# A change to a kernel

A Trainium2 kernel in raw Bass. Each change is traced through the code before it is run; then its result is given, and at the end why.

## The inputs

From the reference program:

~~~python
kernel_name = 'mk_gnn_preln_d2_gnn_r32_7ff68d'
~~~

The reference program's inputs, by name, type and shape:

~~~text
x: float32 [256, 512]
src: int32 [4352]
dst: int32 [4352]
L0_gnn_W: float32 [512, 512]
L0_gnn_b: float32 [512]
L0_gnn_diffusion_weights: float32 [4]
L1_gnn_W1: float32 [512, 2048]
L1_gnn_b1: float32 [2048]
L1_gnn_W2: float32 [2048, 512]
L1_gnn_b2: float32 [512]
~~~

## The kernel

This version passes the check below. Parts that the changes do not touch are left out, as marked.

~~~python
from contextlib import ExitStack
import concourse.bass as bass
from concourse import mybir
F32 = mybir.dt.float32
F32R = mybir.dt.float32r
BF16 = mybir.dt.bfloat16
I32 = mybir.dt.int32
ALU = mybir.AluOpType
ACT = mybir.ActivationFunctionType
AX = mybir.AxisListType
P = 128
EPS = 1e-5
NORM_FLOOR = 1e-12
GROUP = 64
TINY = 1e-30
def gnn_block(nc, x, src, dst, w, b, dw, w1, b1, w2, b2, out):
    N, D = x.shape
    E = src.shape[0]
    H = w1.shape[1]
    NT = N // P
    DT = D // P
    HT = H // P
    ET = E // P
    NG = D // GROUP
    UNIT = DT * D
    UPM = H // D
    PER = D // P
    PAIRS = ET // 2
    assert ET % 2 == 0 and NT == 2
    ONEHOTS = 4
    GROUPS = [2] * ((PAIRS - 3) // 2) + [1] * (PAIRS - (PAIRS - 3) // 2 * 2)
    HALF = D // 2
    ZR = 3
    WARM_START = 18
    WARM_NORM = 24, 8
    UNITS = 1 + 2 * UPM
    RAW = 3
    SLOTS = UNITS - 2
    slot = [u if u < SLOTS else u - SLOTS for u in range(UNITS)]
    with ExitStack() as ctx:
        def sb(name, shape, dt=F32):
            return ctx.enter_context(nc.sbuf_tensor(name, shape, dt))
        def sem(name):
            return ctx.enter_context(nc.semaphore(name))
# ... lines 45 to 48 left out
        work = sb("work", [P, NT, D])
        temp = sb("temp", [P, NT, D])
        feat_hi = sb("feat_hi", [P, DT, N], F32R)
        feat_lo = sb("feat_lo", [P, DT, N], F32R)
        node_hi = sb("node_hi", [P, NT, D], F32R)
        node_lo = sb("node_lo", [P, NT, D], F32R)
# ... lines 55 to 59 left out
        m_t = sb("m_t", [P, NT, N], F32R)
        s_adj = sb("s_adj", [P, NT, N], F32R)
        poly_hi = sb("poly_hi", [P, NT, N], F32R)
        poly_lo = sb("poly_lo", [P, NT, N], F32R)
        b_hi = sb("b_hi", [P, NT, N], F32R)
        b_lo = sb("b_lo", [P, NT, N], F32R)
        column = sb("column", [P, N, 2], BF16)
        row = sb("row", [P, NT])
        ones_r = sb("ones_r", [P, P], F32R)
        eye = sb("eye", [P, NT, N])
        ident_b = sb("ident_b", [P, P], BF16)
        filler = ones_r[:].bitcast(BF16)
        wi_hi = sb("wi_hi", [P, 3, P], F32R)
        wi_lo = sb("wi_lo", [P, 3, P], F32R)
        edge_i = sb("edge_i", [P, 2, ET], I32)
        edge_b = sb("edge_b", [P, PAIRS, 2, 2], BF16)
        ready = sb("ready", [P, 1])
        diag_r = sb("diag_r", [P, NT, N], F32R)
        bias0 = temp[0:1, 0, :]
        bias0_hi = b_hi[0:1].rearrange("p t n -> p (t n)")
        bias0_lo = b_lo[0:1].rearrange("p t n -> p (t n)")
        deg_root_hi = diag_r[0:1, 0, :]
        deg_root_lo = s_adj[0:1, 0, :]
        bias2 = sb("bias2", [1, D])
        bias2_hi = poly_hi[0:1].rearrange("p t n -> p (t n)")
        bias2_lo = poly_lo[0:1].rearrange("p t n -> p (t n)")
        bias1_rows = sb("bias1_rows", [HT, P])
        bias1 = sb("bias1", [P, HT])
        dw_sb = sb("dw_sb", [P, 4])
# ... lines 89 to 97 left out
            sb(n, [P, NT]) for n in ("var_eps2", "rstd2", "scale2", "shift2"))
        row_sum = sb("row_sum", [P, NT])
        r_inv = sb("r_inv", [P, NT])
        r_w3, r_w3_lo = (sb(n, [P, NT]) for n in ("r_w3", "r_w3_lo"))
        r_w3_hi = sb("r_w3_hi", [P, NT], F32R)
        deg = sb("deg", [P, NT])
        dinv = sb("dinv", [P, NT])
        dinv_eye = work[:, 1, 0:N].rearrange("p (t n) -> p t n", n=P)
# ... lines 106 to 111 left out
        ps = [ctx.enter_context(nc.psum_tensor(f"bank{i}", [P, 512], F32)) for i in range(8)]
        ps_count = [ps[0], ps[1]]
        ps_h0t = [ps[2], ps[3]]
        ps_bias1 = ps[6][:, 0:HT]
        ps_q = [ps[4], ps[5]]
        ps_tr = [ps[6], ps[7]]
        ps_kp = [ps[2], ps[3]]
        ps_b = [ps[6], ps[7]]
        ps_deg = [ps[2][:, 384:386], ps[3][:, 384:386]]
        ps_dinv = ps[2][:, 0:N]
        ps_bq = [ps[0], ps[1]]
        ps_agg = [ps[0], ps[1], ps[2], ps[3]]
        ps_z = [ps[6], ps[7], ps[0]]
        V_PARTS = [(0, slice(0, D), ps[2]), (1, slice(0, HALF), ps[3]), (1, slice(HALF, D), ps[1])]
        ps_out = [ps[4], ps[5]]
        halves = [slice(k * HALF, (k + 1) * HALF) for k in range(2)]
        ps_deg_root = ps[5][0:1, 0:N]
        ident = eye[:, 0, 0:P]
        w_eye = temp[:, 1, 0:3 * P].rearrange("p (k n) -> p k n", n=P)
        edges_in, dw_in, bias0_in, bias1_in, bias2_in = (
            sem(n) for n in ("edges_in", "dw_in", "bias0_in", "bias1_in", "bias2_in"))
        x_in = [sem(f"x_in{t}") for t in range(NT)]
        unit_in = [sem(f"unit_in{u}") for u in range(UNITS)]
        stored = sem("stored")
        w_eye_done = sem("w_eye_done")
        iota_done, consts_done, rstd_done, dinv_done, rstd2_done, bias0_lo_done, bias2_lo_done = (
            sem(n) for n in ("iota_done", "consts_done", "rstd_done", "dinv_done", "rstd2_done", "bias0_lo_done",
                             "bias2_lo_done"))
# ... lines 140 to 143 left out
        table_ready = sem("table_ready")
        count_done = [sem(f"count_done{t}") for t in range(NT)]
        poly_hi_done = [sem(f"poly_hi_done{t}") for t in range(NT)]
        h0_done, bias0_hi_done, bias1_done, h0t_hi_done, wi_hi_done = (
            sem(n) for n in ("h0_done", "bias0_hi_done", "bias1_done", "h0t_hi_done", "wi_hi_done"))
        b_hi_done, q_hi_done, relu_done, dinv_row_done, deg_root_hi_done, bias2_hi_done = (
            sem(n) for n in ("b_hi_done", "q_hi_done", "relu_done", "dinv_row_done", "deg_root_hi_done",
                             "bias2_hi_done"))
# ... lines 152 to 154 left out
        ones_done, ident_done, m_t_done, r_hi_done, h1_norm_done = (
            sem(n) for n in ("ones_done", "ident_done", "m_t_done", "r_hi_done", "h1_norm_done"))
        eye_done, var_done, shift_done, onehot_done, h0t_lo_done, s_done, r_done = (
            sem(n) for n in ("eye_done", "var_done", "shift_done", "onehot_done", "h0t_lo_done", "s_done", "r_done"))
        wi_lo_done, poly_lo_done, b_lo_done, q_lo_done, deg_done, dinv_eye_done = (
            sem(n) for n in ("wi_lo_done", "poly_lo_done", "b_lo_done", "q_lo_done", "deg_done", "dinv_eye_done"))
        x1_done, var2_done, shift2_done, h1_lo_done, agg_done, diag_r_done = (
            sem(n) for n in ("x1_done", "var2_done", "shift2_done", "h1_lo_done", "agg_done", "diag_r_done"))
        z_hi_done, z_lo_done, v_lo_done, sum_done, scaled_done, deg_root_lo_done, dve_own = (
            sem(n) for n in ("z_hi_done", "z_lo_done", "v_lo_done", "sum_done", "scaled_done",
                             "deg_root_lo_done", "dve_own"))
        half_done = [sem(f"half_done{k}") for k in range(2)]
        agg_lo_done = sem("agg_lo_done")
        counted, h0t_ps_done, bias1_ps_done, tr_ps_done, kp_ps_done, b_ps_done, q_ps_done = (
            sem(n) for n in ("counted", "h0t_ps_done", "bias1_ps_done", "tr_ps_done", "kp_ps_done", "b_ps_done",
                             "q_ps_done"))
        deg_ps_done, dinv_ps_done, deg_root_ps_done, bq_ps_done, agg_ps_done, z_ps_done, z_used, v_ps_done, out_ps_done = (
            sem(n) for n in ("deg_ps_done", "dinv_ps_done", "deg_root_ps_done", "bq_ps_done", "agg_ps_done", "z_ps_done", "z_used",
# ... lines 173 to 178 left out
        def unit_dram(u):
            return w_rows if u == 0 else w1_rows[u - 1] if u <= UPM else w2_rows[u - 1 - UPM]
        def w_part(part, c):
            return part[:, slot[0], c, :]
        def w1_part(part, c, j):
            return part[:, slot[1 + j // PER], c, (j % PER) * P:(j % PER + 1) * P]
        def w2_part(part, j):
            return part[:, slot[1 + UPM + j // PER], j % PER, :]
        def work_feat(c):
            return work[:].rearrange("p t d -> p (t d)")[:, c * N:(c + 1) * N]
        def split_waits(eng, u, part_done):
            if u == UNITS - 2:
                eng.wait_ge(q_ps_done, NT)
            if u == UNITS - 1:
                eng.wait_ge(z_ps_done, PER)
        block = ctx.enter_context(nc.Block())
        @block.sync
        def _(sp):
# ... lines 197 to 199 left out
            for u in range(UNITS):
# ... lines 201 to 204 left out
                if u == RAW - 1:
                    sp.dma_start(bias1_rows[:], b1.rearrange("(j p) -> j p", p=P)).then_inc(bias1_in, 16)
                    sp.dma_start(bias2[:], b2.rearrange("(o k) -> o k", o=1)).then_inc(bias2_in, 16)
            for t in range(NT):
                for k, at in enumerate(halves):
                    sp.wait_ge(half_done[k], t + 1)
                    sp.dma_start(out_rows[t][:, at], work[:, t, at]).then_inc(stored, 16)
            sp.wait_ge(stored, 16 * NT * len(halves))
        @block.gpsimd
        def _(pool):
            nc.gpsimd.iota(column[:], [[1, N], [0, 2]], base=0, channel_multiplier=0,
                           allow_small_or_imprecise_dtypes=True).then_inc(iota_done, 1)
            nc.gpsimd.iota(row[:], [[P, NT]], base=0, channel_multiplier=1,
                           allow_small_or_imprecise_dtypes=True).then_inc(iota_done, 1)
            nc.gpsimd.memset(minus_half[:], -0.5).then_inc(consts_done, 1)
            nc.gpsimd.memset(tiny[:], TINY).then_inc(consts_done, 1)
            pool.wait_ge(dw_in, 16)
            pool.wait_ge(eye_done, NT)
            for k in range(3):
                nc.gpsimd.tensor_scalar(w_eye[:, k, :], ident, dw_sb[:, k:k + 1], 0.0, ALU.mult,
                                        ALU.add).then_inc(w_eye_done, 1)
            pool.wait_ge(bias0_hi_done, 1)
            nc.gpsimd.tensor_tensor(bias0_lo, bias0, bias0_hi.bitcast(F32),
                                    ALU.subtract).then_inc(bias0_lo_done, 1)
            pool.wait_ge(consts_done, 1)
            pool.wait_ge(var_done, 1)
            nc.gpsimd.tensor_tensor(rstd[:], var_eps[:], minus_half[:], ALU.pow).then_inc(rstd_done, 1)
            def split_lo(u, c):
                pool.wait_ge(hi_done[u], c + 1)
                split_waits(pool, u, lo_done)
                nc.gpsimd.tensor_tensor(wt_lo[:, slot[u], c, :], raw[:, u % RAW, c, :],
                                        wt_hi[:, slot[u], c, :].bitcast(F32), ALU.subtract).then_inc(lo_done[u], 1)
            pool.wait_ge(w_eye_done, 3)
            pool.wait_ge(wi_hi_done, 1)
            nc.gpsimd.tensor_tensor(wi_lo[:], w_eye, wi_hi[:].bitcast(F32), ALU.subtract).then_inc(wi_lo_done, 1)
            for c in range(DT):
                split_lo(0, c)
            for c in range(DT):
                split_lo(1, c)
            for c in range(DT):
                split_lo(2, c)
            pool.wait_ge(bias2_hi_done, 1)
            nc.gpsimd.tensor_tensor(bias2_lo, bias2[:], bias2_hi.bitcast(F32), ALU.subtract).then_inc(bias2_lo_done, 1)
            pool.wait_ge(deg_done, NT)
            nc.gpsimd.tensor_tensor(dinv[:], deg[:], minus_half[:], ALU.pow).then_inc(dinv_done, 1)
            pool.wait_ge(dinv_done, 1)
            nc.gpsimd.tensor_tensor(deg_root[:], deg[:], dinv[:], ALU.mult).then_inc(deg_root_done, 1)
            nc.gpsimd.tensor_scalar(floor_scale[:], dinv[:], 1.0 / NORM_FLOOR, 0.0, ALU.mult,
                                    ALU.add).then_inc(floor_scale_done, 1)
            for c in range(2):
                split_lo(3, c)
            pool.wait_ge(var2_done, 1)
            nc.gpsimd.tensor_tensor(rstd2[:], var_eps2[:], minus_half[:], ALU.pow).then_inc(rstd2_done, 1)
            for c in range(2, DT):
                split_lo(3, c)
            for c in range(2):
                split_lo(4, c)
# ... lines 262 to 268 left out
            for t in range(NT):
                pool.wait_ge(scaled_done, t + 1)
                nc.gpsimd.tensor_tensor(work[:, t, halves[0]], temp[:, t, halves[0]], x_sb[:, t, halves[0]],
                                        ALU.add).then_inc(half_done[0], 1)
        @block.scalar
        def _(act):
            act.dma_start(edge_i[:, 1, :], dst.rearrange("(p t) -> p t", t=ET)).then_inc(edges_in, 16)
            act.dma_start(dw_sb[:], dw.partition_broadcast(P)).then_inc(dw_in, 16)
            act.dma_start(bias0, b.rearrange("(o k) -> o k", o=1)).then_inc(bias0_in, 16)
            def split_hi(u, c):
                if c == 0:
                    act.wait_ge(unit_in[u], 16)
                    split_waits(act, u, hi_done)
                nc.scalar.activation(wt_hi[:, slot[u], c, :], raw[:, u % RAW, c, :], ACT.Copy).then_inc(hi_done[u], 1)
            act.wait_ge(ones_done, 1)
            nc.scalar.activation(ready[:], ones_r[:, 0:1].bitcast(F32), ACT.Sqrt).then_inc(table_ready, 1)
            act.wait_ge(bias0_in, 16)
            nc.scalar.activation(bias0_hi, bias0, ACT.Copy).then_inc(bias0_hi_done, 1)
            act.wait_ge(w_eye_done, 3)
            nc.scalar.activation(wi_hi[:], w_eye, ACT.Copy).then_inc(wi_hi_done, 1)
            act.wait_ge(shift_done, 1)
            for t in range(NT):
                nc.scalar.activation(work[:, t, :], x_sb[:, t, :], ACT.Relu, bias=shift[:, t:t + 1],
                                     scale=rstd[:, t:t + 1]).then_inc(h0_done, 1)
            for c in range(2):
                split_hi(0, c)
            for t in range(2):
                act.wait_ge(h0t_ps_done, t + 1)
                nc.scalar.activation(feat_hi[:, 2 * t:2 * t + 2, :], ps_h0t[t][:].rearrange("p (c n) -> p c n", n=N),
                                     ACT.Copy).then_inc(h0t_hi_done, 1)
                split_hi(0, 2 + t)
            for c in range(DT):
                split_hi(1, c)
            for c in range(2):
                split_hi(2, c)
            act.wait_ge(counted, PAIRS)
            nc.scalar.activation(count_b[:, 0, :], ps_count[0][:, 0:N], ACT.Copy).then_inc(count_done[0], 1)
            def q_hi(t):
                act.wait_ge(q_ps_done, t + 1)
                nc.scalar.activation(node_hi[:, t, :], ps_q[t][:], ACT.Copy).then_inc(q_hi_done, 1)
            act.wait_ge(r_hi_done, 1)
            nc.scalar.activation(poly_hi[:, 0, :], s_adj[:, 0, :].bitcast(F32), ACT.Copy,
                                 scale=r_w3_hi[:, 0:1].bitcast(F32)).then_inc(poly_hi_done[0], 1)
            q_hi(0)
            split_hi(2, 2)
            for t in range(NT):
                act.wait_ge(kp_ps_done, t + 1)
                nc.scalar.activation(poly_hi[:, t, :], ps_kp[t][:, 0:N], ACT.Copy,
                                     scale=r_inv[:, t:t + 1]).then_inc(poly_hi_done[t], 1)
            split_hi(2, 3)
            for t in range(NT):
                act.wait_ge(b_ps_done, t + 1)
                nc.scalar.activation(b_hi[:, t, :], ps_b[t][:, 0:N], ACT.Copy).then_inc(b_hi_done, 1)
            act.wait_ge(bias2_in, 16)
            nc.scalar.activation(bias2_hi, bias2[:], ACT.Copy).then_inc(bias2_hi_done, 1)
            q_hi(1)
            for c in range(2):
                split_hi(3, c)
            for t in range(NT):
                act.wait_ge(bq_ps_done, t + 1)
                nc.scalar.activation(temp[:, t, :], ps_bq[t][:], ACT.Relu, scale=r_inv[:, t:t + 1]).then_inc(relu_done, 1)
            act.wait_ge(dinv_ps_done, 1)
            nc.scalar.activation(dinv_row[:], ps_dinv, ACT.Copy).then_inc(dinv_row_done, 1)
            split_hi(3, 2)
            act.wait_ge(deg_root_ps_done, 1)
            nc.scalar.activation(deg_root_hi, ps_deg_root, ACT.Copy).then_inc(deg_root_hi_done, 1)
            act.wait_ge(bias1_ps_done, 1)
            nc.scalar.activation(bias1[:], ps_bias1, ACT.Copy).then_inc(bias1_done, 1)
            split_hi(3, 3)
            act.wait_ge(shift2_done, 1)
            nc.scalar.activation(node_hi[:, 0, :], x_sb[:, 0, :], ACT.Relu, bias=shift2[:, 0:1],
                                 scale=scale2[:, 0:1]).then_inc(h1_hi_done, 1)
            for t in range(1, NT):
                act.wait_ge(h1_norm_done, t)
                nc.scalar.activation(node_hi[:, t, :], temp[:, t, :], ACT.Relu).then_inc(h1_hi_done, 1)
            for c in range(2):
                split_hi(4, c)
# ... lines 346 to 379 left out
        def _(dve):
            own = [0]
            def mine(ins):
                own[0] += 1
                ins.then_inc(dve_own, 1)
                return own[0]
            def after(ins):
                dve.wait_ge(dve_own, mine(ins))
# ... lines 388 to 396 left out
            def onehot(g):
                q, n = sum(GROUPS[:g]), GROUPS[g]
                if q + n > ONEHOTS:
                    dve.wait_ge(counted, q + n - ONEHOTS)
                full = [P, 2 * n, N, 2]
                nc.vector.tensor_tensor(
                    onehots[:, q % ONEHOTS:q % ONEHOTS + n].rearrange("p q s v e -> p (q s) v e"),
                    edge_b[:, q:q + n].rearrange("p q s e -> p (q s) e").unsqueeze(2).broadcast_to(full),
                    column[:].unsqueeze(1).broadcast_to(full), ALU.is_equal).then_inc(onehot_done, n)
# ... lines 406 to 412 left out
            dve.wait_ge(dve_own, n_aggr)
            nc.vector.tensor_scalar(var_eps[:], mean_var[:, :, 1], EPS, None, ALU.add).then_inc(var_done, 1)
            onehot(1)
            dve.wait_ge(rstd_done, 1)
            nc.vector.scalar_tensor_tensor(out=shift[:], in0=mean_var[:, :, 0], scalar=-1.0, in1=rstd[:],
                                           op0=ALU.mult, op1=ALU.mult).then_inc(shift_done, 1)
            for g in range(2, len(GROUPS)):
                onehot(g)
            for k in range(2):
                dve.wait_ge(h0t_hi_done, k + 1)
                nc.vector.tensor_tensor(feat_lo[:, 2 * k:2 * k + 2, :], ps_h0t[k][:].rearrange("p (c n) -> p c n", n=N),
                                        feat_hi[:, 2 * k:2 * k + 2, :].bitcast(F32), ALU.subtract).then_inc(h0t_lo_done, 1)
            dve.wait_ge(counted, PAIRS)
            nc.vector.tensor_copy(count_b[:, 1, :], ps_count[1][:, 0:N]).then_inc(count_done[1], 1)
            for t in range(NT):
                dve.wait_ge(tr_ps_done, t + 1)
                nc.vector.scalar_tensor_tensor(out=s_adj[:, t, :], in0=ps_tr[t][:, 0:N], scalar=1.0,
                                               in1=eye[:, t, :], op0=ALU.min, op1=ALU.add,
                                               accum_out=row_sum[:, t:t + 1]).then_inc(s_done, 1)
            dve.wait_ge(s_done, NT)
            after(nc.vector.reciprocal(r_inv[:], row_sum[:]))
            nc.vector.tensor_scalar(r_w3_hi[:], r_inv[:], dw_sb[:, 3:4], None, ALU.mult).then_inc(r_hi_done, 1)
            n_w3 = mine(nc.vector.tensor_scalar(r_w3[:], r_inv[:], dw_sb[:, 3:4], None, ALU.mult))
            dve.wait_ge(r_hi_done, 1)
            nc.vector.tensor_scalar(poly_hi[:, 1, :], s_adj[:, 1, :].bitcast(F32), r_w3_hi[:, 1:2].bitcast(F32), None,
                                    ALU.mult).then_inc(poly_hi_done[1], 1)
            dve.wait_ge(dve_own, n_w3)
            after(nc.vector.tensor_tensor(r_w3_lo[:], r_w3[:], r_w3_hi[:].bitcast(F32), ALU.subtract))
            for t in range(NT):
                nc.vector.tensor_scalar(poly_lo[:, t, :], s_adj[:, t, :].bitcast(F32), r_w3_lo[:, t:t + 1], None,
                                        ALU.mult).then_inc(poly_lo_done, 1)
            for t in range(NT):
                nc.vector.tensor_scalar(diag_r[:, t, :], eye[:, t, :], row_sum[:, t:t + 1], None, ALU.mult).then_inc(diag_r_done, 1)
            def q_lo(t):
                dve.wait_ge(q_hi_done, t + 1)
                nc.vector.tensor_tensor(node_lo[:, t, :], ps_q[t][:], node_hi[:, t, :].bitcast(F32),
                                        ALU.subtract).then_inc(q_lo_done, 1)
            q_lo(0)
            for t in range(NT):
                dve.wait_ge(count_done[t], 1)
                nc.vector.tensor_tensor(m_t[:, t, :], ps_count[t][:, 0:N], eye[:, t, :], ALU.add).then_inc(m_t_done, 1)
            for t in range(NT):
                dve.wait_ge(poly_hi_done[t], 2)
                nc.vector.scalar_tensor_tensor(out=poly_lo[:, t, :], in0=ps_kp[t][:, 0:N], scalar=r_inv[:, t:t + 1],
                                               in1=poly_hi[:, t, :].bitcast(F32), op0=ALU.mult,
                                               op1=ALU.subtract).then_inc(poly_lo_done, 1)
            for t in range(NT):
                dve.wait_ge(b_hi_done, t + 1)
                nc.vector.tensor_tensor(b_lo[:, t, :], ps_b[t][:, 0:N], b_hi[:, t, :].bitcast(F32),
                                        ALU.subtract).then_inc(b_lo_done, 1)
            q_lo(1)
            for t in range(NT):
                dve.wait_ge(deg_ps_done, t + 1)
                nc.vector.tensor_copy(deg[:, t:t + 1], ps_deg[t][:, 0:1]).then_inc(deg_done, 1)
            for t in range(NT):
                dve.wait_ge(dinv_done, 1)
                nc.vector.tensor_scalar(dinv_eye[:, t, :], ident, dinv[:, t:t + 1], None, ALU.mult).then_inc(dinv_eye_done, 1)
            def x1(t):
                dve.wait_ge(relu_done, t + 1)
                nc.vector.tensor_tensor(x_sb[:, t, :], temp[:, t, :], x_sb[:, t, :], ALU.add).then_inc(x1_done, 1)
            def x1_stats(t):
                dve.wait_ge(x1_done, t + 1)
                return mine(nc.vector.bn_stats(stats2[:, t, :], x_sb[:, t, :]))
            def x1_norm(t):
                return nc.vector.tensor_scalar(temp[:, t, :], x_sb[:, t, :], mean_var2[:, t, 0:1],
                                               scale2[:, t:t + 1], ALU.subtract, ALU.mult)
            def h1_lo(t):
                dve.wait_ge(h1_hi_done, t + 1)
                for k in range(2):
                    at = slice(k * HALF, (k + 1) * HALF)
                    nc.vector.scalar_tensor_tensor(out=node_lo[:, t, at], in0=temp[:, t, at], scalar=0.0,
                                                   in1=node_hi[:, t, at].bitcast(F32), op0=ALU.max,
                                                   op1=ALU.subtract).then_inc(h1_lo_done, 1)
# ... lines 486 to 558 left out
        def _(pe):
            def product(bank, terms, done=None, start=True, stop=True, skip_group_check=False):
                for i, (stationary, moving) in enumerate(terms):
                    last = nc.tensor.matmul(bank, stationary, moving, start=start and i == 0,
                                            stop=stop and i == len(terms) - 1, skip_group_check=skip_group_check)
                if done is not None:
                    last.then_inc(done, 1)
            def q_terms(t):
                at = slice(t * P, (t + 1) * P)
                return ([(ones_r[0:1, :], bias0_hi), (ones_r[0:1, :], bias0_lo)]
                        + [(feat_hi[:, c, at], w_part(wt_hi, c)) for c in range(DT)]
                        + [(feat_hi[:, c, at], w_part(wt_lo, c)) for c in range(DT)]
                        + [(feat_lo[:, c, at], w_part(wt_hi, c)) for c in range(DT)])
            terms = [q_terms(t) for t in range(NT)]
            LAST = len(terms[0])
            def q_part(t, first, end):
                product(ps_q[t][:], terms[t][first:end], q_ps_done if end == LAST else None, start=first == 0,
                        stop=end == LAST)
            def keep_warm(bank, count):
                for _ in range(count):
                    nc.tensor.matmul(bank[:, 0:N], filler[:, 0:P], filler, start=True, stop=True)
            pe.wait_ge(ones_done, 1)
            keep_warm(ps_q[0], WARM_START)
            for q in range(PAIRS):
# ... lines 583 to 593 left out
                if q in (5, 7):
                    k = (q - 5) // 2
                    pe.wait_ge(h0_done, NT)
                    for c in (2 * k, 2 * k + 1):
                        for n in range(NT):
                            at = (c % 2) * N + n * P
                            last = nc.tensor.transpose(ps_h0t[k][:, at:at + P], work[:, n, c * P:(c + 1) * P], ident)
                    last.then_inc(h0t_ps_done, 1)
                if q in (11, 13):
                    k = (q - 11) // 2
                    pe.wait_ge(h0t_hi_done, k + 1)
                    pe.wait_ge(hi_done[0], 2 * k + 2)
                    q_part(0, 2 + 2 * k, 4 + 2 * k)
            q_part(1, 2, 4)
            for t in range(NT):
# ... lines 609 to 611 left out
                for s in range(NT):
                    pe.wait_ge(count_done[s], 1)
                    last = nc.tensor.matmul(ps_tr[t][:, s * P:(s + 1) * P], count_b[:, s, t * P:(t + 1) * P], ident_b[:],
                                            start=False, stop=s == NT - 1, skip_group_check=True)
                last.then_inc(tr_ps_done, 1)
            pe.wait_ge(lo_done[0], DT)
            q_part(0, 6, 10)
            pe.wait_ge(h0t_lo_done, 2)
            q_part(0, 10, LAST)
            def times_wi(banks, k, start):
                for m in range(NT):
                    for part in (wi_hi, wi_lo):
                        nc.tensor.matmul(banks[m][:, 0:N], part[:, k, :], s_adj[:, m, :], start=start and part is wi_hi,
                                         stop=False, skip_group_check=True)
            def times_poly(banks, before, done):
                for c in range(NT):
                    pe.wait_ge(poly_hi_done[c], before + 1)
                    pe.wait_ge(poly_lo_done, before * NT + c + 1)
                    for m in range(NT):
                        at = slice(m * P, (m + 1) * P)
                        for part in (poly_hi, poly_lo):
                            last = nc.tensor.matmul(banks[m][:, 0:N], s_adj[:, c, at], part[:, c, :], start=False,
                                                    stop=c == NT - 1 and part is poly_lo, skip_group_check=True)
                        if c == NT - 1:
                            last.then_inc(done, 1)
            pe.wait_ge(s_done, NT)
            pe.wait_ge(wi_lo_done, 1)
            times_wi(ps_kp, 2, True)
            times_wi(ps_b, 1, True)
            q_part(1, 4, 7)
            times_poly(ps_kp, 0, kp_ps_done)
            pe.wait_ge(diag_r_done, NT)
            for m in range(NT):
                for part in (wi_hi, wi_lo):
                    nc.tensor.matmul(ps_b[m][:, 0:N], part[:, 0, :], diag_r[:, m, :], start=False,
                                     stop=False, skip_group_check=True)
            q_part(1, 7, 10)
            times_poly(ps_b, 1, b_ps_done)
            q_part(1, 10, LAST)
            pe.wait_ge(m_t_done, NT)
            for t in range(NT):
                product(ps_deg[t], [(m_t[:, s, t * P:(t + 1) * P], ones_r[:, 0:2]) for s in range(NT)], deg_ps_done)
            for s in range(NT):
                pe.wait_ge(b_lo_done, s + 1)
                pe.wait_ge(q_lo_done, s + 1)
                for t in range(NT):
                    at = slice(t * P, (t + 1) * P)
                    product(ps_bq[t][:], [(l[:, s, at], r[:, s, :]) for l, r in
                                          ((b_hi, node_hi), (b_lo, node_hi), (b_hi, node_lo))],
                            bq_ps_done if s == NT - 1 else None, start=s == 0, stop=s == NT - 1)
            pe.wait_ge(dinv_eye_done, NT)
            for t in range(NT):
                last = nc.tensor.matmul(ps_dinv[:, t * P:(t + 1) * P], ones_r[:].bitcast(F32), dinv_eye[:, t, :],
                                        start=True, stop=True)
            last.then_inc(dinv_ps_done, 1)
            pe.wait_ge(deg_root_done, 1)
            for t in range(NT):
                last = nc.tensor.matmul(ps_deg_root[:, t * P:(t + 1) * P], deg_root[:, t:t + 1], ident, start=True,
                                        stop=True)
            last.then_inc(deg_root_ps_done, 1)
            pe.wait_ge(bias1_in, 16)
            nc.tensor.transpose(ps_bias1, bias1_rows[:], ident[0:HT, 0:HT]).then_inc(bias1_ps_done, 1)
            keep_warm(ps_z[1], WARM_NORM[0])
            pe.wait_ge(deg_root_lo_done, 1)
            pe.wait_ge(bias2_lo_done, 1)
            for k, cols in enumerate(halves):
                for t in range(NT):
# ... lines 679 to 691 left out
            def hidden_high(j, c):
                product(ps_z[j % ZR][:, 0:N], [(w1_part(part, c, j), feat_hi[:, c, :]) for part in (wt_hi, wt_lo)],
                        start=c == 0, stop=False)
            def hidden_low(j, c):
                product(ps_z[j % ZR][:, 0:N], [(w1_part(wt_hi, c, j), feat_lo[:, c, :])],
                        z_ps_done if c == DT - 1 else None, start=False, stop=c == DT - 1)
            def hidden(j):
                pe.wait_ge(lo_done[1 + j // PER], DT)
                pe.wait_ge(z_done, j - ZR + 1)
                for c in range(DT):
                    hidden_high(j, c)
                for c in range(DT):
                    hidden_low(j, c)
            def project(j, part, done=None):
                t, cols, bank = part
                pe.wait_ge(z_lo_done, j + 1)
                pe.wait_ge(lo_done[1 + UPM + j // PER], j % PER + 1)
                at = slice(t * P, (t + 1) * P)
                product(bank[:, 0:cols.stop - cols.start], [(l[:, j % ZR, at], w2_part(r, j)[:, cols])
                                     for l, r in ((z_hi, wt_hi), (z_lo, wt_hi), (z_hi, wt_lo))],
                        done, start=j == 0, stop=j == HT - 1)
# ... lines 713 to 722 left out
            LAG = 2
# ... lines 724 to 740 left out
_INS = ['x', 'src', 'dst', 'L0_gnn_W', 'L0_gnn_b', 'L0_gnn_diffusion_weights', 'L1_gnn_W1', 'L1_gnn_b1', 'L1_gnn_W2',
        'L1_gnn_b2']
def kernel(**inputs):
# ... lines 744 to 749 left out
    for name in _INS:
        a = _np.ascontiguousarray(inputs[name])
        arrays[f"in_{name}"] = a
        args.append(nc.dram_tensor(f"in_{name}", a.shape, _mybir.dt.from_np(a.dtype), kind="ExternalInput").ap())
    out = nc.dram_tensor("out", inputs['x'].shape, _mybir.dt.float32, kind="ExternalOutput").ap()
# ... lines 755 to 758 left out
~~~

## The check

Each version is built for the chip and then run in the instruction-level simulator with its race detector on. The run must end, and the outputs must be finite and agree with the reference within bounds. A version can fail by a data race, a semaphore race, a deadlock, NaN or inf, wrong values, a read of memory that it has not written, or a refusal by the build. The simulator fills memory that was never written with NaN and refuses most reads of bytes that still belong to an earlier tile.

## Change 1, to the kernel above

~~~diff
--- before.py
+++ after.py
@@ -61,6 +61,7 @@
         s_adj = sb("s_adj", [P, NT, N], F32R)
         poly_hi = sb("poly_hi", [P, NT, N], F32R)
         poly_lo = sb("poly_lo", [P, NT, N], F32R)
+        b_sum = sb("b_sum", [P, NT, N])
         b_hi = sb("b_hi", [P, NT, N], F32R)
         b_lo = sb("b_lo", [P, NT, N], F32R)
         column = sb("column", [P, N, 2], BF16)
@@ -69,16 +70,13 @@
         eye = sb("eye", [P, NT, N])
         ident_b = sb("ident_b", [P, P], BF16)
         filler = ones_r[:].bitcast(BF16)
-        wi_hi = sb("wi_hi", [P, 3, P], F32R)
-        wi_lo = sb("wi_lo", [P, 3, P], F32R)
         edge_i = sb("edge_i", [P, 2, ET], I32)
         edge_b = sb("edge_b", [P, PAIRS, 2, 2], BF16)
         ready = sb("ready", [P, 1])
-        diag_r = sb("diag_r", [P, NT, N], F32R)
         bias0 = temp[0:1, 0, :]
         bias0_hi = b_hi[0:1].rearrange("p t n -> p (t n)")
         bias0_lo = b_lo[0:1].rearrange("p t n -> p (t n)")
-        deg_root_hi = diag_r[0:1, 0, :]
+        deg_root_hi = s_adj[0:1, 1, :]
         deg_root_lo = s_adj[0:1, 0, :]
         bias2 = sb("bias2", [1, D])
         bias2_hi = poly_hi[0:1].rearrange("p t n -> p (t n)")
@@ -98,8 +96,10 @@
             sb(n, [P, NT]) for n in ("var_eps2", "rstd2", "scale2", "shift2"))
         row_sum = sb("row_sum", [P, NT])
         r_inv = sb("r_inv", [P, NT])
-        r_w3, r_w3_lo = (sb(n, [P, NT]) for n in ("r_w3", "r_w3_lo"))
-        r_w3_hi = sb("r_w3_hi", [P, NT], F32R)
+        r_hi = sb("r_hi", [P, NT], F32R)
+        r_lo = sb("r_lo", [P, NT])
+        r_w3 = sb("r_w3", [P, NT])
+        r_w0 = sb("r_w0", [P, NT])
         deg = sb("deg", [P, NT])
         dinv = sb("dinv", [P, NT])
         dinv_eye = work[:, 1, 0:N].rearrange("p (t n) -> p t n", n=P)
@@ -115,7 +115,7 @@
         ps_bias1 = ps[6][:, 0:HT]
         ps_q = [ps[4], ps[5]]
         ps_tr = [ps[6], ps[7]]
-        ps_kp = [ps[2], ps[3]]
+        ps_srs = [ps[2], ps[3]]
         ps_b = [ps[6], ps[7]]
         ps_deg = [ps[2][:, 384:386], ps[3][:, 384:386]]
         ps_dinv = ps[2][:, 0:N]
@@ -127,13 +127,12 @@
         halves = [slice(k * HALF, (k + 1) * HALF) for k in range(2)]
         ps_deg_root = ps[5][0:1, 0:N]
         ident = eye[:, 0, 0:P]
-        w_eye = temp[:, 1, 0:3 * P].rearrange("p (k n) -> p k n", n=P)
         edges_in, dw_in, bias0_in, bias1_in, bias2_in = (
             sem(n) for n in ("edges_in", "dw_in", "bias0_in", "bias1_in", "bias2_in"))
         x_in = [sem(f"x_in{t}") for t in range(NT)]
         unit_in = [sem(f"unit_in{u}") for u in range(UNITS)]
         stored = sem("stored")
-        w_eye_done = sem("w_eye_done")
+        r_w0_done, b_base_done = sem("r_w0_done"), sem("b_base_done")
         iota_done, consts_done, rstd_done, dinv_done, rstd2_done, bias0_lo_done, bias2_lo_done = (
             sem(n) for n in ("iota_done", "consts_done", "rstd_done", "dinv_done", "rstd2_done", "bias0_lo_done",
                              "bias2_lo_done"))
@@ -144,8 +143,8 @@
         table_ready = sem("table_ready")
         count_done = [sem(f"count_done{t}") for t in range(NT)]
         poly_hi_done = [sem(f"poly_hi_done{t}") for t in range(NT)]
-        h0_done, bias0_hi_done, bias1_done, h0t_hi_done, wi_hi_done = (
-            sem(n) for n in ("h0_done", "bias0_hi_done", "bias1_done", "h0t_hi_done", "wi_hi_done"))
+        h0_done, bias0_hi_done, bias1_done, h0t_hi_done = (
+            sem(n) for n in ("h0_done", "bias0_hi_done", "bias1_done", "h0t_hi_done"))
         b_hi_done, q_hi_done, relu_done, dinv_row_done, deg_root_hi_done, bias2_hi_done = (
             sem(n) for n in ("b_hi_done", "q_hi_done", "relu_done", "dinv_row_done", "deg_root_hi_done",
                              "bias2_hi_done"))
@@ -156,17 +155,17 @@
             sem(n) for n in ("ones_done", "ident_done", "m_t_done", "r_hi_done", "h1_norm_done"))
         eye_done, var_done, shift_done, onehot_done, h0t_lo_done, s_done, r_done = (
             sem(n) for n in ("eye_done", "var_done", "shift_done", "onehot_done", "h0t_lo_done", "s_done", "r_done"))
-        wi_lo_done, poly_lo_done, b_lo_done, q_lo_done, deg_done, dinv_eye_done = (
-            sem(n) for n in ("wi_lo_done", "poly_lo_done", "b_lo_done", "q_lo_done", "deg_done", "dinv_eye_done"))
-        x1_done, var2_done, shift2_done, h1_lo_done, agg_done, diag_r_done = (
-            sem(n) for n in ("x1_done", "var2_done", "shift2_done", "h1_lo_done", "agg_done", "diag_r_done"))
+        b_sum_done, poly_lo_done, b_lo_done, q_lo_done, deg_done, dinv_eye_done = (
+            sem(n) for n in ("b_sum_done", "poly_lo_done", "b_lo_done", "q_lo_done", "deg_done", "dinv_eye_done"))
+        x1_done, var2_done, shift2_done, h1_lo_done, agg_done = (
+            sem(n) for n in ("x1_done", "var2_done", "shift2_done", "h1_lo_done", "agg_done"))
         z_hi_done, z_lo_done, v_lo_done, sum_done, scaled_done, deg_root_lo_done, dve_own = (
             sem(n) for n in ("z_hi_done", "z_lo_done", "v_lo_done", "sum_done", "scaled_done",
                              "deg_root_lo_done", "dve_own"))
         half_done = [sem(f"half_done{k}") for k in range(2)]
         agg_lo_done = sem("agg_lo_done")
-        counted, h0t_ps_done, bias1_ps_done, tr_ps_done, kp_ps_done, b_ps_done, q_ps_done = (
-            sem(n) for n in ("counted", "h0t_ps_done", "bias1_ps_done", "tr_ps_done", "kp_ps_done", "b_ps_done",
+        counted, h0t_ps_done, bias1_ps_done, tr_ps_done, srs_ps_done, b_ps_done, q_ps_done = (
+            sem(n) for n in ("counted", "h0t_ps_done", "bias1_ps_done", "tr_ps_done", "srs_ps_done", "b_ps_done",
                              "q_ps_done"))
         deg_ps_done, dinv_ps_done, deg_root_ps_done, bq_ps_done, agg_ps_done, z_ps_done, z_used, v_ps_done, out_ps_done = (
             sem(n) for n in ("deg_ps_done", "dinv_ps_done", "deg_root_ps_done", "bq_ps_done", "agg_ps_done", "z_ps_done", "z_used",
@@ -218,11 +217,6 @@
                            allow_small_or_imprecise_dtypes=True).then_inc(iota_done, 1)
             nc.gpsimd.memset(minus_half[:], -0.5).then_inc(consts_done, 1)
             nc.gpsimd.memset(tiny[:], TINY).then_inc(consts_done, 1)
-            pool.wait_ge(dw_in, 16)
-            pool.wait_ge(eye_done, NT)
-            for k in range(3):
-                nc.gpsimd.tensor_scalar(w_eye[:, k, :], ident, dw_sb[:, k:k + 1], 0.0, ALU.mult,
-                                        ALU.add).then_inc(w_eye_done, 1)
             pool.wait_ge(bias0_hi_done, 1)
             nc.gpsimd.tensor_tensor(bias0_lo, bias0, bias0_hi.bitcast(F32),
                                     ALU.subtract).then_inc(bias0_lo_done, 1)
@@ -234,28 +228,36 @@
                 split_waits(pool, u, lo_done)
                 nc.gpsimd.tensor_tensor(wt_lo[:, slot[u], c, :], raw[:, u % RAW, c, :],
                                         wt_hi[:, slot[u], c, :].bitcast(F32), ALU.subtract).then_inc(lo_done[u], 1)
-            pool.wait_ge(w_eye_done, 3)
-            pool.wait_ge(wi_hi_done, 1)
-            nc.gpsimd.tensor_tensor(wi_lo[:], w_eye, wi_hi[:].bitcast(F32), ALU.subtract).then_inc(wi_lo_done, 1)
             for c in range(DT):
                 split_lo(0, c)
             for c in range(DT):
                 split_lo(1, c)
-            for c in range(DT):
+            pool.wait_ge(dw_in, 16)
+            pool.wait_ge(s_done, NT)
+            nc.gpsimd.tensor_scalar(r_w0[:], row_sum[:], dw_sb[:, 0:1], 0.0, ALU.mult, ALU.add).then_inc(r_w0_done, 1)
+            pool.wait_ge(r_w0_done, 1)
+            for t in range(NT):
+                nc.gpsimd.tensor_scalar(b_sum[:, t, :], eye[:, t, :], r_w0[:, t:t + 1], 0.0, ALU.mult,
+                                        ALU.add).then_inc(b_base_done, 1)
+            for t in range(NT):
+                pool.wait_ge(b_base_done, t + 1)
+                nc.gpsimd.scalar_tensor_tensor(out=b_sum[:, t, :], in0=s_adj[:, t, :].bitcast(F32), scalar=dw_sb[:, 1:2],
+                                               in1=b_sum[:, t, :], op0=ALU.mult, op1=ALU.add).then_inc(b_base_done, 1)
+            for c in range(DT - 1):
                 split_lo(2, c)
-            pool.wait_ge(bias2_hi_done, 1)
-            nc.gpsimd.tensor_tensor(bias2_lo, bias2[:], bias2_hi.bitcast(F32), ALU.subtract).then_inc(bias2_lo_done, 1)
             pool.wait_ge(deg_done, NT)
             nc.gpsimd.tensor_tensor(dinv[:], deg[:], minus_half[:], ALU.pow).then_inc(dinv_done, 1)
             pool.wait_ge(dinv_done, 1)
             nc.gpsimd.tensor_tensor(deg_root[:], deg[:], dinv[:], ALU.mult).then_inc(deg_root_done, 1)
             nc.gpsimd.tensor_scalar(floor_scale[:], dinv[:], 1.0 / NORM_FLOOR, 0.0, ALU.mult,
                                     ALU.add).then_inc(floor_scale_done, 1)
-            for c in range(2):
-                split_lo(3, c)
+            split_lo(2, DT - 1)
+            pool.wait_ge(bias2_hi_done, 1)
+            nc.gpsimd.tensor_tensor(bias2_lo, bias2[:], bias2_hi.bitcast(F32), ALU.subtract).then_inc(bias2_lo_done, 1)
+            split_lo(3, 0)
             pool.wait_ge(var2_done, 1)
             nc.gpsimd.tensor_tensor(rstd2[:], var_eps2[:], minus_half[:], ALU.pow).then_inc(rstd2_done, 1)
-            for c in range(2, DT):
+            for c in range(1, DT):
                 split_lo(3, c)
             for c in range(2):
                 split_lo(4, c)
@@ -284,8 +286,6 @@
             nc.scalar.activation(ready[:], ones_r[:, 0:1].bitcast(F32), ACT.Sqrt).then_inc(table_ready, 1)
             act.wait_ge(bias0_in, 16)
             nc.scalar.activation(bias0_hi, bias0, ACT.Copy).then_inc(bias0_hi_done, 1)
-            act.wait_ge(w_eye_done, 3)
-            nc.scalar.activation(wi_hi[:], w_eye, ACT.Copy).then_inc(wi_hi_done, 1)
             act.wait_ge(shift_done, 1)
             for t in range(NT):
                 nc.scalar.activation(work[:, t, :], x_sb[:, t, :], ACT.Relu, bias=shift[:, t:t + 1],
@@ -308,20 +308,21 @@
                 nc.scalar.activation(node_hi[:, t, :], ps_q[t][:], ACT.Copy).then_inc(q_hi_done, 1)
             act.wait_ge(r_hi_done, 1)
             nc.scalar.activation(poly_hi[:, 0, :], s_adj[:, 0, :].bitcast(F32), ACT.Copy,
-                                 scale=r_w3_hi[:, 0:1].bitcast(F32)).then_inc(poly_hi_done[0], 1)
+                                 scale=r_hi[:, 0:1].bitcast(F32)).then_inc(poly_hi_done[0], 1)
             q_hi(0)
             split_hi(2, 2)
-            for t in range(NT):
-                act.wait_ge(kp_ps_done, t + 1)
-                nc.scalar.activation(poly_hi[:, t, :], ps_kp[t][:, 0:N], ACT.Copy,
-                                     scale=r_inv[:, t:t + 1]).then_inc(poly_hi_done[t], 1)
+            act.wait_ge(r_done, 1)
+            for t in range(NT):
+                act.wait_ge(srs_ps_done, t + 1)
+                nc.scalar.activation(poly_hi[:, t, :], ps_srs[t][:, 0:N], ACT.Copy,
+                                     scale=r_w3[:, t:t + 1]).then_inc(poly_hi_done[t], 1)
             split_hi(2, 3)
             for t in range(NT):
-                act.wait_ge(b_ps_done, t + 1)
-                nc.scalar.activation(b_hi[:, t, :], ps_b[t][:, 0:N], ACT.Copy).then_inc(b_hi_done, 1)
+                act.wait_ge(b_sum_done, t + 1)
+                nc.scalar.activation(b_hi[:, t, :], b_sum[:, t, :], ACT.Copy).then_inc(b_hi_done, 1)
+            q_hi(1)
             act.wait_ge(bias2_in, 16)
             nc.scalar.activation(bias2_hi, bias2[:], ACT.Copy).then_inc(bias2_hi_done, 1)
-            q_hi(1)
             for c in range(2):
                 split_hi(3, c)
             for t in range(NT):
@@ -431,34 +432,41 @@
                                                accum_out=row_sum[:, t:t + 1]).then_inc(s_done, 1)
             dve.wait_ge(s_done, NT)
             after(nc.vector.reciprocal(r_inv[:], row_sum[:]))
-            nc.vector.tensor_scalar(r_w3_hi[:], r_inv[:], dw_sb[:, 3:4], None, ALU.mult).then_inc(r_hi_done, 1)
-            n_w3 = mine(nc.vector.tensor_scalar(r_w3[:], r_inv[:], dw_sb[:, 3:4], None, ALU.mult))
+            nc.vector.tensor_copy(r_hi[:], r_inv[:]).then_inc(r_hi_done, 1)
+            dve.wait_ge(dw_in, 16)
+            nc.vector.tensor_scalar(r_w3[:], r_inv[:], dw_sb[:, 3:4], None, ALU.mult).then_inc(r_done, 1)
             dve.wait_ge(r_hi_done, 1)
-            nc.vector.tensor_scalar(poly_hi[:, 1, :], s_adj[:, 1, :].bitcast(F32), r_w3_hi[:, 1:2].bitcast(F32), None,
+            n_lo = mine(nc.vector.tensor_tensor(r_lo[:], r_inv[:], r_hi[:].bitcast(F32), ALU.subtract))
+            nc.vector.tensor_scalar(poly_hi[:, 1, :], s_adj[:, 1, :].bitcast(F32), r_hi[:, 1:2].bitcast(F32), None,
                                     ALU.mult).then_inc(poly_hi_done[1], 1)
-            dve.wait_ge(dve_own, n_w3)
-            after(nc.vector.tensor_tensor(r_w3_lo[:], r_w3[:], r_w3_hi[:].bitcast(F32), ALU.subtract))
-            for t in range(NT):
-                nc.vector.tensor_scalar(poly_lo[:, t, :], s_adj[:, t, :].bitcast(F32), r_w3_lo[:, t:t + 1], None,
+            dve.wait_ge(dve_own, n_lo)
+            for t in range(NT):
+                nc.vector.tensor_scalar(poly_lo[:, t, :], s_adj[:, t, :].bitcast(F32), r_lo[:, t:t + 1], None,
                                         ALU.mult).then_inc(poly_lo_done, 1)
-            for t in range(NT):
-                nc.vector.tensor_scalar(diag_r[:, t, :], eye[:, t, :], row_sum[:, t:t + 1], None, ALU.mult).then_inc(diag_r_done, 1)
             def q_lo(t):
                 dve.wait_ge(q_hi_done, t + 1)
                 nc.vector.tensor_tensor(node_lo[:, t, :], ps_q[t][:], node_hi[:, t, :].bitcast(F32),
                                         ALU.subtract).then_inc(q_lo_done, 1)
-            q_lo(0)
             for t in range(NT):
                 dve.wait_ge(count_done[t], 1)
                 nc.vector.tensor_tensor(m_t[:, t, :], ps_count[t][:, 0:N], eye[:, t, :], ALU.add).then_inc(m_t_done, 1)
+            q_lo(0)
             for t in range(NT):
                 dve.wait_ge(poly_hi_done[t], 2)
-                nc.vector.scalar_tensor_tensor(out=poly_lo[:, t, :], in0=ps_kp[t][:, 0:N], scalar=r_inv[:, t:t + 1],
+                nc.vector.scalar_tensor_tensor(out=poly_lo[:, t, :], in0=ps_srs[t][:, 0:N], scalar=r_w3[:, t:t + 1],
                                                in1=poly_hi[:, t, :].bitcast(F32), op0=ALU.mult,
                                                op1=ALU.subtract).then_inc(poly_lo_done, 1)
             for t in range(NT):
+                dve.wait_ge(b_base_done, NT + t + 1)
+                n_b = mine(nc.vector.scalar_tensor_tensor(out=b_sum[:, t, :], in0=ps_srs[t][:, 0:N], scalar=dw_sb[:, 2:3],
+                                                          in1=b_sum[:, t, :], op0=ALU.mult, op1=ALU.add))
+            for t in range(NT):
+                dve.wait_ge(dve_own, n_b - NT + 1 + t)
+                dve.wait_ge(b_ps_done, t + 1)
+                nc.vector.tensor_tensor(b_sum[:, t, :], ps_b[t][:, 0:N], b_sum[:, t, :], ALU.add).then_inc(b_sum_done, 1)
+            for t in range(NT):
                 dve.wait_ge(b_hi_done, t + 1)
-                nc.vector.tensor_tensor(b_lo[:, t, :], ps_b[t][:, 0:N], b_hi[:, t, :].bitcast(F32),
+                nc.vector.tensor_tensor(b_lo[:, t, :], b_sum[:, t, :], b_hi[:, t, :].bitcast(F32),
                                         ALU.subtract).then_inc(b_lo_done, 1)
             q_lo(1)
             for t in range(NT):
@@ -618,11 +626,6 @@
             q_part(0, 6, 10)
             pe.wait_ge(h0t_lo_done, 2)
             q_part(0, 10, LAST)
-            def times_wi(banks, k, start):
-                for m in range(NT):
-                    for part in (wi_hi, wi_lo):
-                        nc.tensor.matmul(banks[m][:, 0:N], part[:, k, :], s_adj[:, m, :], start=start and part is wi_hi,
-                                         stop=False, skip_group_check=True)
             def times_poly(banks, before, done):
                 for c in range(NT):
                     pe.wait_ge(poly_hi_done[c], before + 1)
@@ -630,35 +633,31 @@
                     for m in range(NT):
                         at = slice(m * P, (m + 1) * P)
                         for part in (poly_hi, poly_lo):
-                            last = nc.tensor.matmul(banks[m][:, 0:N], s_adj[:, c, at], part[:, c, :], start=False,
-                                                    stop=c == NT - 1 and part is poly_lo, skip_group_check=True)
+                            last = nc.tensor.matmul(banks[m][:, 0:N], s_adj[:, c, at], part[:, c, :],
+                                                    start=c == 0 and part is poly_hi,
+                                                    stop=c == NT - 1 and part is poly_lo)
                         if c == NT - 1:
                             last.then_inc(done, 1)
+            q_part(1, 4, 5)
             pe.wait_ge(s_done, NT)
-            pe.wait_ge(wi_lo_done, 1)
-            times_wi(ps_kp, 2, True)
-            times_wi(ps_b, 1, True)
-            q_part(1, 4, 7)
-            times_poly(ps_kp, 0, kp_ps_done)
-            pe.wait_ge(diag_r_done, NT)
-            for m in range(NT):
-                for part in (wi_hi, wi_lo):
-                    nc.tensor.matmul(ps_b[m][:, 0:N], part[:, 0, :], diag_r[:, m, :], start=False,
-                                     stop=False, skip_group_check=True)
-            q_part(1, 7, 10)
+            times_poly(ps_srs, 0, srs_ps_done)
+            q_part(1, 5, 10)
             times_poly(ps_b, 1, b_ps_done)
             q_part(1, 10, LAST)
-            pe.wait_ge(m_t_done, NT)
-            for t in range(NT):
-                product(ps_deg[t], [(m_t[:, s, t * P:(t + 1) * P], ones_r[:, 0:2]) for s in range(NT)], deg_ps_done)
             for s in range(NT):
-                pe.wait_ge(b_lo_done, s + 1)
-                pe.wait_ge(q_lo_done, s + 1)
+                for l, r, l_done, r_done in ((b_hi, node_hi, b_hi_done, q_hi_done), (b_lo, node_hi, b_lo_done, q_hi_done),
+                                             (b_hi, node_lo, b_hi_done, q_lo_done)):
+                    pe.wait_ge(l_done, s + 1)
+                    pe.wait_ge(r_done, s + 1)
+                    for t in range(NT):
+                        final = s == NT - 1 and r is node_lo
+                        product(ps_bq[t][:], [(l[:, s, t * P:(t + 1) * P], r[:, s, :])],
+                                bq_ps_done if final else None, start=s == 0 and l is b_hi and r is node_hi, stop=final)
+                if s == 0:
+                    pe.wait_ge(b_hi_done, NT)
+                pe.wait_ge(m_t_done, NT)
                 for t in range(NT):
-                    at = slice(t * P, (t + 1) * P)
-                    product(ps_bq[t][:], [(l[:, s, at], r[:, s, :]) for l, r in
-                                          ((b_hi, node_hi), (b_lo, node_hi), (b_hi, node_lo))],
-                            bq_ps_done if s == NT - 1 else None, start=s == 0, stop=s == NT - 1)
+                    product(ps_deg[t], [(m_t[:, s, t * P:(t + 1) * P], ones_r[:, 0:2]) for s in range(NT)], deg_ps_done)
             pe.wait_ge(dinv_eye_done, NT)
             for t in range(NT):
                 last = nc.tensor.matmul(ps_dinv[:, t * P:(t + 1) * P], ones_r[:].bitcast(F32), dinv_eye[:, t, :],
~~~

### Trace

1. The diff in order.
- Buffers: adds `b_sum` [128, 2, 256] fp32; drops `wi_hi`, `wi_lo`, `diag_r`; `deg_root_hi` moves to `s_adj[0:1, 1, :]`; `r_hi`, `r_lo`, `r_w3`, `r_w0` replace the old `r_w3` family.
- Names: `ps_kp` becomes `ps_srs` (banks 2, 3); `w_eye` goes; `r_w0_done`, `b_base_done`, `b_sum_done`, `srs_ps_done` appear.
- Pool: `w_eye` and `wi_lo` work goes; `r_w0` and two passes over `b_sum` appear; `split_lo(2, 3)`, `bias2_lo` and `split_lo(3, *)` move.
- ACT: no `wi_hi`; `poly_hi` scales by `r_hi`, then `r_w3`; `b_hi` reads `b_sum`; `q_hi(1)` moves before bias2.
- DVE: new r chain, `m_t` before `q_lo(0)`, two `b_sum` passes, `b_lo` from `b_sum`.
- PE: no `times_wi`; `times_poly` opens with `start`; `ps_bq` products are reordered; the `ps_deg` products move inside the `for s` loop.

2. Space. `b_sum` costs 2 KiB per partition. `wi_hi` and `wi_lo` free 3 KiB and `diag_r` 2 KiB. Use shrinks.

3. Algebra. Are the four terms intact? Pool forms `b_sum` = eye·row_sum·w0, then adds s_adj·w1. The first `times_poly` multiplies S by (r·S), giving SRS. DVE adds w2·SRS. The second polynomial is r·w3·SRS, so `ps_b` holds w3·SRSRS, which DVE adds. All four terms are there, and `r_hi`/`r_lo` split r. `start=c == 0 and part is poly_hi` opens each bank once, and the two m groups are in different banks.

4. Pool chain. `wait_ge(s_done, NT)` covers `row_sum` and `s_adj`; `wait_ge(dw_in, 16)` covers `dw_sb`; `r_w0_done` covers `r_w0`. `b_base_done` reaches 1 and 2 for the first pass, 3 and 4 for the second. The second pass waits 1 and 2. DVE waits `NT + t + 1` = 3 and 4. All increments come from Pool. The operands are all in SBUF, and each core reads only partitions it wrote itself. Closed.

5. DVE on `b_sum`. `n_b` is the second ticket, so `n_b - NT + 1 + t` is the first ticket for t=0 and the second for t=1. The add then waits `b_ps_done`, and `b_sum_done` reaches 1, 2. ACT reads `b_sum[:, t]` after `b_sum_done` t+1, and DVE's `b_lo` waits `b_hi_done`. In each addition only one tensor input is in PSUM, which the Trainium skill's PSUM page requires of VectorE.

6. `poly_hi` rewrites. PE's first pass adds to `srs_ps_done` at c=1, m=0 and then m=1. ACT's rewrite of `poly_hi[:, 0]` at value 1 touches only the c=0 half, already read for both m. The half for t=1 waits for 2. `poly_lo` follows `poly_hi_done[t]` >= 2. `r_w3` is covered by `wait_ge(r_done, 1)`. `bias2_hi` over `poly_hi[0:1]` comes after `b_sum_done` = 2, hence after `b_ps_done` = 2 and after DVE's `poly_lo`. Closed.

7. Does the moved `deg_root_hi` overwrite a live `s_adj`? Its write needs `deg_root_ps_done`, behind `deg_root_done`. Pool's read of `s_adj` precedes `deg_root` on Pool, and PE's `times_poly` reads precede that PE product. Closed.

8. Banks 0 and 1. The first `ps_bq` product needs `b_hi_done` >= 1, hence `b_sum_done` >= 1, which DVE posts after its `m_t` instructions; ACT's `count_b` read precedes its `b_hi`. The old counts are read first.

9. Deadlock. Pool's `split_lo(2, 2)` needs ACT's `split_hi(2, 2)`, after `q_hi(0)`, needing `q_part(0, 10, LAST)`, which needs `lo_done[0]` and `h0t_lo_done`. Pool's dinv waits `deg_done` = 2; PE runs deg first at s=0, after `b_lo_done` 1 and `q_lo_done` 1. DVE's `q_lo(1)` needs `q_hi(1)`, behind both `b_hi` and `q_part(1, 10, LAST)`. No cycle appears. The loop variable `r_done` in the PE function shadows the semaphore only there; no printed PE line needs the outer one.

10. Banks 2 and 3 before the first deg product. DVE reads `ps_srs` for `poly_lo` and `b_sum`. At s=0, `pe.wait_ge(b_hi_done, NT)` implies `b_sum_done` = 2, so those reads are over, and ACT's are too. The first write to columns 384:386 is ordered.

11. How often does the deg product run? `if s == 0:` encloses only `pe.wait_ge(b_hi_done, NT)`. The line `pe.wait_ge(m_t_done, NT)` and the following `for t in range(NT):` stand at the indentation of the `if`, within `for s`. So:
- s=0: `product(ps_deg[0], ...)`, `product(ps_deg[1], ...)`, `deg_ps_done` 1, 2.
- s=1: the same two again, `deg_ps_done` 3, 4. The comprehension has its own s, so each call is a full product with `start=True`.

12. What orders the second writes after DVE's reads? DVE does `wait_ge(deg_ps_done, t + 1)`, then `tensor_copy(deg[:, t:t + 1], ps_deg[t][:, 0:1])`. Values 1 and 2 let both copies go after the s=0 products. At s=1 PE waits for `b_hi_done` 2, `q_hi_done` 2, `b_lo_done` 2, `q_lo_done` 2 and `m_t_done` 2. The latest on DVE is `q_lo_done` 2, from `q_lo(1)`, and the deg copies come after `q_lo(1)` in DVE's program. PE has no wait on `deg_done` or `dinv_done` there; `pe.wait_ge(dinv_eye_done, NT)` comes only after the loop. So PE's write to bank 2, columns 384:386, and DVE's read of column 384 are unordered, and likewise in bank 3.

13. Could it be harmless because the values are the same? A matching value does not order the accesses. The Trainium skill's PSUM page says a TensorE write and a VectorE read of one bank and quadrant at once collide. The two `ps_bq` matmuls of the `node_lo` term put some time between `q_lo(1)` and the rewrite, but that is timing, not a wait. `deg_ps_done` itself is raised only by PE, in order, so the semaphore use is not the fault.

14. Weighing. Space, algebra, legality, `b_sum` and the aliases close, and the printed waits make no cycle. The repeated deg product leaves a PE write and a DVE read of the same PSUM bytes unordered on every schedule. The forecast is a data race on `ps_deg`, at the s=1 trip.

Verdict before the run: it fails with a data race (chance of passing: 6 in 100).

### Result

The version was refused by the build.

~~~text
ValueError: I-121: Engine Pool is invalid for TensorScalarPtr instruction. Must be DVE. A scalar_tensor_tensor runs only on the Vector engine (DVE), and the compiler refuses the program. Use nc.vector.scalar_tensor_tensor
  line 754, in kernel: gnn_block(nc, *args, out)
  line 212, in gnn_block: @block.gpsimd
  line 244, in _: nc.gpsimd.scalar_tensor_tensor(out=b_sum[:, t, :], in0=s_adj[:, t, :].bitcast(F32), scalar=dw_sb[:, 1:2],
~~~

## Trying a fix

The message names line 244, the second Pool pass over `b_sum`: `nc.gpsimd.scalar_tensor_tensor` lowers to TensorScalarPtr, which the build accepts only on DVE. Change 1 added it to form s_adj·w1 + b_sum. No other printed Pool line uses that form. Step 4 checked waits and memory, not the engine's legality. A repair must supply the same sum in forms Pool already uses: a `tensor_scalar` product into a buffer that nothing else uses, then a waited `tensor_tensor` add. This keeps the base terms on Pool. A private buffer avoids live aliases in `temp` and `b_lo`. The refusal also hid the fault of steps 11 and 12: the `ps_deg` products run at s=1 too, unordered with the DVE copies. They belong under `if s == 0:`.

~~~diff
--- before.py
+++ after.py
@@ -63,4 +63,5 @@
         poly_lo = sb("poly_lo", [P, NT, N], F32R)
         b_sum = sb("b_sum", [P, NT, N])
+        b_adj = sb("b_adj", [P, NT, N])
         b_hi = sb("b_hi", [P, NT, N], F32R)
         b_lo = sb("b_lo", [P, NT, N], F32R)
@@ -134,4 +135,5 @@
         stored = sem("stored")
         r_w0_done, b_base_done = sem("r_w0_done"), sem("b_base_done")
+        b_adj_done = sem("b_adj_done")
         iota_done, consts_done, rstd_done, dinv_done, rstd2_done, bias0_lo_done, bias2_lo_done = (
             sem(n) for n in ("iota_done", "consts_done", "rstd_done", "dinv_done", "rstd2_done", "bias0_lo_done",
@@ -241,7 +243,11 @@
                                         ALU.add).then_inc(b_base_done, 1)
             for t in range(NT):
+                nc.gpsimd.tensor_scalar(b_adj[:, t, :], s_adj[:, t, :].bitcast(F32), dw_sb[:, 1:2], 0.0, ALU.mult,
+                                        ALU.add).then_inc(b_adj_done, 1)
+            for t in range(NT):
                 pool.wait_ge(b_base_done, t + 1)
-                nc.gpsimd.scalar_tensor_tensor(out=b_sum[:, t, :], in0=s_adj[:, t, :].bitcast(F32), scalar=dw_sb[:, 1:2],
-                                               in1=b_sum[:, t, :], op0=ALU.mult, op1=ALU.add).then_inc(b_base_done, 1)
+                pool.wait_ge(b_adj_done, t + 1)
+                nc.gpsimd.tensor_tensor(b_sum[:, t, :], b_adj[:, t, :], b_sum[:, t, :],
+                                        ALU.add).then_inc(b_base_done, 1)
             for c in range(DT - 1):
                 split_lo(2, c)
@@ -656,7 +662,7 @@
                 if s == 0:
                     pe.wait_ge(b_hi_done, NT)
-                pe.wait_ge(m_t_done, NT)
-                for t in range(NT):
-                    product(ps_deg[t], [(m_t[:, s, t * P:(t + 1) * P], ones_r[:, 0:2]) for s in range(NT)], deg_ps_done)
+                    pe.wait_ge(m_t_done, NT)
+                    for t in range(NT):
+                        product(ps_deg[t], [(m_t[:, s, t * P:(t + 1) * P], ones_r[:, 0:2]) for s in range(NT)], deg_ps_done)
             pe.wait_ge(dinv_eye_done, NT)
             for t in range(NT):
~~~

Pool now uses only forms it used before, and `b_base_done` still ends at 4, so the DVE waits stand. `b_adj` adds 2 KiB per partition; with `b_sum` that is 4 KiB against 5 KiB freed. The `ps_deg` products run once, `deg_ps_done` ends at 2, and no rewrite meets the DVE copies. The added semaphore is a small risk. What remains is a fault in left-out lines, such as a reader of `s_adj` or a use of the shadowed `r_done`; a pass is likely. Chance of passing: 85 in 100.

The patched version passed the check.

The pass confirms that the build accepts the split sum and that the check finds no race; the patched version was not run on a chip. It cures the refusal, keeps the base terms on Pool, and gives up 2 KiB per partition. The `if s == 0:` hunk was not tested alone. "A repair must supply the same sum in forms Pool already uses" is too strong, as the message itself offers `nc.vector.scalar_tensor_tensor`. "live aliases in `temp` and `b_lo`" is unsupported. Both printed reads of `bias0` precede the split on Pool. The products that read `bias0_lo` in `b_lo` are in left-out lines, but they open the `ps_q` sums, so they must stand before `q_part(1, 2, 4)` and thus before the `s_done` that Pool waits for.

## Why change 1 failed

What decides is which engine may issue an instruction, whatever its operands and waits. The rule comes from the message. Before the change, the printed Pool code had no such instruction. Pool's `tensor_scalar` with `dw_sb[:, k:k + 1]` passed, so a per-partition scalar is no bar in itself.

For the hidden second fault, a wait must order DVE's read of a PSUM bank before PE's rewrite. Before the change the `ps_deg` products stood ahead of the `ps_bq` loop and ran once.

On a chip. The build refuses this version, so no program exists and nothing reaches a chip.

The trace in hindsight. The forecast was right that the version fails and wrong about how: it named a data race, and the build refused the version. Step 4 noted "The operands are all in SBUF", traced the waits, and closed without asking whether Pool may issue the instruction. Step 1 had already reduced it to one of "two passes over `b_sum`", and step 14 then said that legality closes. The printed code gave a warning: every other `scalar_tensor_tensor` shown is `nc.vector`, and the printed Pool compute code before the change uses only `tensor_scalar`, `tensor_tensor`, `iota` and `memset`. That is a reason to doubt, though not a proof.

The race of steps 11 to 13 does follow from the code, but no run showed it: the build stopped first, and the patched version issues the deg products under `if s == 0:` only.

To carry over. When a change moves or adds arithmetic on an engine's queue, check that the engine may issue that very instruction, apart from whether it can reach the operands. `scalar_tensor_tensor` runs on the Vector engine only, while `tensor_scalar` and `tensor_tensor` passed on Pool here.
